# A change to a kernel

A Trainium2 kernel in Tile for eight cores. Each change is traced through the code before it is run; then its result is given, and at the end why.

## The inputs

From the reference program:

~~~python
kernel_name = 'mk_macaron_d1_jaxref_r8_3c3bdf'
~~~

The reference program's inputs, by name, type and shape, before any split over the cores:

~~~text
L0_attn_x: bfloat16 [1, 1024, 256]
L0_attn_Wq: bfloat16 [256, 256]
L0_attn_bq: bfloat16 [256]
L0_attn_Wk: bfloat16 [256, 64]
L0_attn_bk: bfloat16 [64]
L0_attn_Wv: bfloat16 [256, 64]
L0_attn_bv: bfloat16 [64]
L0_attn_Wo: bfloat16 [256, 256]
L0_attn_bo: bfloat16 [256]
L0_ffn_gate_w: bfloat16 [16, 256]
L0_ffn_sgate_w: bfloat16 [1, 256]
L0_ffn_w13: bfloat16 [16, 352, 256]
L0_ffn_w2: bfloat16 [16, 256, 176]
L0_ffn_shared_gate_up_w: bfloat16 [1408, 256]
L0_ffn_shared_down_w: bfloat16 [256, 704]
~~~

## The kernel

This version passes the check below.

~~~python
import numpy as np
import concourse.bass as bass
from concourse import mybir
from concourse.kernels.custom_comms.mesh import (
    tile_mesh_allgather_device,
    tile_mesh_alltoall_device,
    tile_mesh_einops_device,
)
F32, BF, I32 = mybir.dt.float32, mybir.dt.bfloat16, mybir.dt.int32
AF, ALU, AX = mybir.ActivationFunctionType, mybir.AluOpType, mybir.AxisListType
GROUPS = [list(range(8))]
CORES = ("core_a", "core_b", "hbm")
EPS = 1e-5
NI = 440
KI = 110
Z_MIN, Z_MAX = 1e-20, 1e30
def input_shard_spec():
    return {
        "L0_ffn_w13": (CORES, None, None),
        "L0_ffn_w2": (CORES, None, None),
        "L0_ffn_shared_down_w": (None, CORES),
    }
def _core_table():
    tab = np.zeros((8, 128, 80), np.float32)
    p = np.arange(128)
    upper = p >= 64
    ab = (p % 32) // 16
    inv = 1.0 / 10000.0 ** (np.arange(0, 8, 2, dtype=np.float32) / 8)
    for c in range(8):
        pos = np.where(upper, 64 * (15 - c) + p - 64, 64 * c + p).astype(np.float32)
        f = np.outer(pos, inv.astype(np.float32))
        tab[c, :, 0:8] = np.repeat(np.cos(f), 2, axis=1)
        s = np.repeat(np.sin(f), 2, axis=1)
        s[:, 0::2] *= -1
        tab[c, :, 8:16] = s
        for i in range(1, 8):
            m = float(c + i < 8)
            k = i - 1
            tab[c, :, 16 + k] = np.where(ab == 0, 1 - m, m)
            tab[c, :, 23 + k] = np.where(ab == 1, m, 0)
            tab[c, :, 30 + k] = np.where(ab == 1, 1 - m, 0)
            tab[c, :, 37 + k] = m
            tab[c, :, 44 + k] = np.where(upper, 1 - m, 0)
            tab[c, :, 51 + k] = np.where(upper, 0, 1 - m)
            tab[c, :, 58 + k] = np.where(upper, 1, m)
            tab[c, :, 65 + k] = np.where(upper, 0, 1 - m)
        tab[c, :, 72] = ab == 0
        tab[c, :, 73] = ab == 1
    return tab
def _safe_table():
    t = np.zeros((8, 128, 3, 9, 128), np.float32)
    q = np.arange(128)[:, None] % 64
    key = np.arange(128)[None, :]
    row_ab = np.arange(128) // 16
    for c in range(8):
        for i in range(9):
            first_b = c + i < 8
            for ab in range(2):
                if i == 0:
                    ok = (key < 64) | (key - 64 <= q) if ab else np.zeros((128, 128), bool)
                elif i == 8:
                    ok = (key <= q) & (key < 64) if ab == 0 else np.zeros((128, 128), bool)
                else:
                    mine = np.where(key < 64, first_b, True) == bool(ab)
                    ok = np.broadcast_to(mine, (128, 128))
                t[c, :, ab, i] = np.where(ok, 0.0, -1e30)
            kab = 1 if i == 0 else 0 if i == 8 else np.where(np.arange(128) < 64, int(first_b), 1)
            t[c, :, 2, i] = np.where(row_ab[:, None] == kab, -1.0, 0.0)
    return t
def _static_table():
    t = np.zeros((128, 392), np.float32)
    p = np.arange(128)
    t[:, 0:128] = np.eye(128)
    q = np.arange(64)
    t[:, 128:192] = (p[:, None] % 64) == q[None]
    t[:, 192:256] = np.where((p[:, None] < 64) | ((p[:, None] - 64) <= q[None]), 0.0, -1e30)
    t[:, 256:320] = np.where(p[:, None] % 64 <= q[None], 0.0, -1e30)
    for ab in range(2):
        for j in range(4):
            for d in range(9):
                t[32 * j + 16 * (1 - ab) + d, 320 + 36 * ab + 9 * j + d] = 1.0
    return t
def kernel(tc, ins, outs):
    nc = tc.nc
    import ml_dtypes
    ins = {k: v.ap() if hasattr(v, "ap") and callable(v.ap) else v[:] for k, v in ins.items()}
    core_tab = nc.inline_tensor(_core_table(), name="core_tab")
    stat_tab = nc.inline_tensor(_static_table().astype(ml_dtypes.bfloat16), name="stat_tab")
    safe_tab = nc.inline_tensor(_safe_table().astype(ml_dtypes.bfloat16), name="safe_tab")
    x_in = ins["L0_attn_x"][0]
    out = outs[0][0]
    mm, tr = nc.tensor.matmul, nc.tensor.transpose
    act, V = nc.scalar.activation, nc.vector
    from contextlib import ExitStack
    with ExitStack() as es:
        cp = es.enter_context(tc.sbuf_pool(name="consts", bufs=1))
        wk = es.enter_context(tc.sbuf_pool(name="work", bufs=3))
        stat = cp.tile([128, 392], BF, name="stat")
        xin = cp.tile([128, 8, 256], BF, name="xin")
        w13n = cp.tile([88, 8, 256], BF, name="w13n")
        shn = cp.tile([88, 2, 256], BF, name="shn")
        w2n = cp.tile([128, 2, NI], BF, name="w2n")
        gn = cp.tile([19, 256], BF, name="gn")
        tab = cp.tile([128, 80], F32, name="tab")
        xown = cp.tile([128, 256], BF, name="xown")
        wqkv = cp.tile([128, 2, 704], BF, name="wqkv")
        bqkv = cp.tile([1, 704], BF, name="bqkv")
        wo = cp.tile([128, 2, 256], BF, name="wo")
        bo = cp.tile([1, 256], BF, name="bo")
        ones = cp.tile([1, 128], BF, name="ones")
        ET = mybir.EngineType
        w13 = ins["L0_ffn_w13"].flatten_outer_dims()
        w2 = ins["L0_ffn_w2"]
        shw = ins["L0_ffn_shared_gate_up_w"]
        ld = tc.manual_schedule(engines={ET.SP, ET.PE, ET.Activation, ET.DVE})
        es.enter_context(ld)
        nc.sync.dma_start(out=xin[:, 0:4], in_=x_in[0:512].rearrange("(p b) h -> p b h", b=4))
        nc.scalar.dma_start(out=xin[:, 4:8], in_=x_in[512:1024].rearrange("(p b) h -> p b h", b=4))
        nc.sync.dma_start(out=stat[:], in_=stat_tab[:])
        nc.scalar.dma_start(out=w13n[:], in_=w13.rearrange("(q p) h -> p q h", p=88))
        nc.sync.dma_start(out=gn[0:16], in_=ins["L0_ffn_gate_w"][:])
        nc.sync.dma_start(out=gn[18:19], in_=ins["L0_ffn_sgate_w"][:])
        for e in range(2):
            nc.sync.dma_start(
                out=w2n[:, :, e * 176 : (e + 1) * 176],
                in_=w2[e].rearrange("(k p) i -> p k i", p=128),
            )
        nc.sync.dma_start(
            out=w2n[:, :, 352:440],
            in_=ins["L0_ffn_shared_down_w"].rearrange("(k p) i -> p k i", p=128),
        )
        pid = nc.gpsimd.partition_id()
        nc.gpsimd.dma_start(out=gn[16:18], in_=ins["L0_ffn_gate_w"][bass.ds(pid * 2, 2)])
        nc.gpsimd.dma_start(out=shn[:], in_=shw.rearrange("(t r) h -> r t h", t=2)[bass.ds(pid * 88, 88)])
        nc.gpsimd.dma_start(out=tab[:], in_=core_tab[bass.ds(pid, 1)].rearrange("o p f -> (o p) f"))
        nc.gpsimd.dma_start(out=xown[0:64], in_=x_in[bass.ds(pid * 64, 64)])
        nc.gpsimd.dma_start(out=xown[64:128], in_=x_in[bass.ds(960 - pid * 64, 64)])
        nc.sync.dma_start(out=wqkv[:, :, 192:448], in_=ins["L0_attn_Wq"].rearrange("(k p) n -> p k n", p=128))
        nc.sync.dma_start(out=wqkv[:, :, 0:64], in_=ins["L0_attn_Wk"].rearrange("(k p) n -> p k n", p=128))
        nc.sync.dma_start(out=wqkv[:, :, 64:128], in_=ins["L0_attn_Wv"].rearrange("(k p) n -> p k n", p=128))
        nc.sync.dma_start(out=bqkv[:, 192:448], in_=ins["L0_attn_bq"].unsqueeze(0))
        nc.sync.dma_start(out=bqkv[:, 0:64], in_=ins["L0_attn_bk"].unsqueeze(0))
        nc.sync.dma_start(out=bqkv[:, 64:128], in_=ins["L0_attn_bv"].unsqueeze(0))
        nc.sync.dma_start(out=wo[:], in_=ins["L0_attn_Wo"].rearrange("(k p) n -> p k n", p=128))
        nc.sync.dma_start(out=bo[:], in_=ins["L0_attn_bo"].unsqueeze(0))
        for o in range(2):
            for dst, a, n in ((128, 0, 64), (448, 192, 256)):
                nc.gpsimd.tensor_copy(
                    wqkv[:, :, dst + o : dst + n : 2], wqkv[:, :, a + 1 - o : a + n : 2]
                )
                nc.gpsimd.tensor_copy(bqkv[:, dst + o : dst + n : 2], bqkv[:, a + 1 - o : a + n : 2])
        ident = stat[:, 0:128]
        istack = stat[:, 128:192]
        zer = cp.tile([128, 512], BF, name="zer")
        V.memset(zer[:], 0.0)
        V.memset(ones[:], 1.0)
        onec = cp.tile([128, 1], BF, name="onec")
        V.memset(onec[:], 1.0)
        epsb = cp.tile([128, 1], F32, name="epsb")
        V.memset(epsb[:], EPS)
        w2T = cp.tile([128, 4, 256], BF, name="w2T")
        V.memset(w2T[96:128], 0.0)
        qpad = cp.tile([128, 8, 4, 2, 2, 8], BF, name="qpad")
        V.memset(qpad[:], 0.0)
        vst = cp.tile([128, 9, 8, 32], BF, name="vst")
        V.memset(vst[:], 0.0)
        WT = cp.tile([128, 2, 2 * NI], BF, name="WT")
        gT = cp.tile([128, 2, 19], BF, name="gT")
        WTall = cp.tile([128, 8, 2, 2 * NI], BF, name="WTall")
        w2Tall = cp.tile([128, 8, 4, 256], BF, name="w2Tall")
        xnT = cp.tile([128, 8, 2, 128], BF, name="xnT")
        part = cp.tile([128, 8, 256], BF, name="part")
        got = cp.tile([128, 8, 256], BF, name="got")
        LNEXP = lambda: nc.scalar.preload_act_table_set("natural_log_exp_and_others")
        SILU = lambda: nc.scalar.preload_act_table_set("silu_and_others")
        def rsqrt(var, dst, n):
            l = wk.tile([128, n], F32, tag="l%d" % n, name="l")
            act(l[:], var, AF.Ln, bias=epsb[:])
            act(dst, l[:], AF.Exp, scale=-0.5)
        def router(lg, n, own, coef_e, coef_s):
            ne = own[1] - own[0]
            ncol = max(16, own[1])
            shp = lambda c, nm: wk.tile([128, n, c], F32, tag="%s%d" % (nm, n), name=nm)
            top, ls, th = shp(8, "top"), shp(18, "ls"), shp(19, "th")
            for t in range(n):
                V.max(top[:, t], lg[:, t, 0:16])
            act(th[:, :, 18:19], lg[:, :, ncol : ncol + 1], AF.Tanh, scale=0.5)
            yield
            V.tensor_tensor(
                ls[:, :, 0:ncol], top[:, :, 0:1].to_broadcast([128, n, ncol]), lg[:, :, 0:ncol], ALU.subtract
            )
            act(th[:, :, 0:ncol], ls[:, :, 0:ncol], AF.Tanh, scale=0.5)
            mk = shp(ne, "mk")
            V.tensor_tensor(
                mk[:], lg[:, :, own[0] : own[1]], top[:, :, 3:4].to_broadcast([128, n, ne]), ALU.is_ge
            )
            V.tensor_scalar(coef_s, th[:, :, 18:19], 0.25, 0.25, ALU.mult, ALU.add)
            yield
            V.tensor_scalar(th[:, :, 0:ncol], th[:, :, 0:ncol], 1.0, None, ALU.add)
            yield
            rc, sm, rs = shp(18, "rc"), shp(1, "sm"), shp(1, "rs")
            V.reciprocal(rc[:, :, 0:ncol], th[:, :, 0:ncol])
            yield
            V.tensor_reduce(sm[:], rc[:, :, 0:16], AX.X, ALU.add)
            V.scalar_tensor_tensor(mk[:], rc[:, :, own[0] : own[1]], 0.5, mk[:], ALU.subtract, ALU.mult)
            yield
            V.tensor_scalar(sm[:], sm[:], 2.0, -16.0, ALU.mult, ALU.add)
            yield
            V.reciprocal(rs[:], sm[:])
            yield
            V.tensor_tensor(coef_e, mk[:], rs[:].to_broadcast([128, n, ne]), ALU.mult)
        def weave(steps, fill=()):
            fill = list(fill)
            for _ in steps:
                if fill:
                    fill.pop(0)()
            for f in fill:
                f()
        def ffn_gu(ps, xT, wt):
            g = ps.tile([128, NI], F32, tag="g", name="g", bufs=2)
            u = ps.tile([128, NI], F32, tag="u", name="u", bufs=2)
            for k in range(2):
                mm(g[:], lhsT=xT[k], rhs=wt[:, k, 0:NI], start=k == 0, stop=k == 1)
            for k in range(2):
                mm(u[:], lhsT=xT[k], rhs=wt[:, k, NI : 2 * NI], start=k == 0, stop=k == 1)
            sg = wk.tile([128, NI], F32, tag="sg", name="sg")
            act(sg[:], g[:], AF.Silu)
            return sg, u
        def ffn_tr(ps, gu, coefs, tick, reverse):
            sg, u = gu
            h = wk.tile([128, NI], BF, tag="h", name="h")
            for (a, b), cf in zip(((0, 176), (176, 352), (352, 440)), coefs):
                V.scalar_tensor_tensor(h[:, a:b], sg[:, a:b], cf, u[:, a:b], ALU.mult, ALU.mult)
                tick()
            hp = ps.tile([128, 4, 128], BF, tag="hp", name="hp", bufs=2)
            for k in range(4):
                tr(hp[0:KI, k], h[:, k * KI : (k + 1) * KI], ident)
            hT = wk.tile([KI, 4, 128], BF, tag="hT", name="hT")
            src = hp[0:KI]
            if reverse:
                nc.scalar.copy(
                    hT[:].rearrange("i k (d a) -> i k d a", d=8), src.rearrange("i k (d a) -> i k d a", d=8)[:, :, ::-1]
                )
            else:
                nc.scalar.copy(hT[:], src)
            return hT
        def ffn_down(hT, w2t, out_ps, start, stop):
            for k in range(4):
                mm(out_ps, lhsT=hT[:, k], rhs=w2t[0:KI, k], start=start and k == 0, stop=stop and k == 3)
        def ffn(ps, n, xT, wt, w2t, coefs, out_ps, start, stop, done, tick=lambda: None, at=lambda t: None, reverse=lambda t: False):
            gus, hTs = {}, {}
            gus[0] = ffn_gu(ps, xT(0), wt(0))
            for t in range(n + 1):
                if t + 1 < n:
                    gus[t + 1] = ffn_gu(ps, xT(t + 1), wt(t + 1))
                at(t)
                if t == n - 1:
                    hTs[t] = ffn_tr(ps, gus.pop(t), coefs(t), tick, reverse(t))
                if t >= 1:
                    o = out_ps(t - 1)
                    ffn_down(hTs.pop(t - 1), w2t(t - 1), o, start(t - 1), stop(t - 1))
                    done(t - 1, o)
                    tick()
                if t < n - 1:
                    hTs[t] = ffn_tr(ps, gus.pop(t), coefs(t), tick, reverse(t))
        with tc.psum_pool(name="psA", bufs=1) as ps:
            LNEXP()
            mv = cp.tile([128, 8, 2], F32, name="mv")
            rstd = cp.tile([128, 8], F32, name="rstd")
            lg = ps.tile([128, 8, 19], F32, tag="lg", name="lg", bufs=1)
            state = {"wrm": ps.tile([128, 512], F32, tag="g", name="wrm", bufs=2)}
            def warm(n, w=512):
                for i in range(n):
                    mm(state["wrm"][:, 0:w], lhsT=zer[:, 0:128], rhs=zer[:, 0:w], start=True, stop=True)
            warm(12)
            coef = cp.tile([128, 8, 3], F32, name="coef")
            sts, xns = {}, {}
            def stats(t):
                sts[t] = wk.tile([128, 6], F32, tag="st8", name="st8", bufs=8)
                V.bn_stats(sts[t][:], xin[:, t])
            def norm(t):
                xns[t] = wk.tile([128, 256], BF, tag="xn", name="xn", bufs=8)
                V.tensor_scalar(xns[t][:], xin[:, t], mv[:, t, 0:1], rstd[:, t : t + 1], ALU.subtract, ALU.mult)
            def ln_tr(t, copy=None):
                xp = ps.tile([128, 2, 128], BF, tag="hp", name="xp", bufs=2)
                for k in range(2):
                    tr(xp[:, k], xns[t][:, k * 128 : (k + 1) * 128], ident)
                (copy or nc.scalar.copy)(xnT[:, t], xp[:])
            def logits(t):
                for k in range(2):
                    mm(lg[:, t], lhsT=xnT[:, t, k], rhs=gT[:, k], start=k == 0, stop=k == 1)
            blocks = [w13n[:, 0], w13n[:, 1], w13n[:, 4], w13n[:, 5], shn[:, 0]]
            blocks += [w13n[:, 2], w13n[:, 3], w13n[:, 6], w13n[:, 7], shn[:, 1]]
            gp = ps.tile([128, 2, 20], BF, tag="out", name="gp", bufs=1)
            for k in range(2):
                tr(gp[:, k, 0:19], gn[:, k * 128 : (k + 1) * 128], ident[0:19, 0:19])
            for b in range(2):
                for t in range(4 * b, 4 * b + 4):
                    stats(t)
                for t in range(4 * b, 4 * b + 4):
                    V.bn_aggr(mv[:, t], sts[t][:])
                rsqrt(mv[:, 4 * b : 4 * b + 4, 1], rstd[:, 4 * b : 4 * b + 4], 4)
                if b == 0:
                    nc.scalar.copy(gT[:], gp[:, :, 0:19])
            SILU()
            for t in range(4):
                norm(t)
            wps = [ps.tile([128, 2 * NI], BF, tag="u", name="wp", bufs=2) for k in range(2)]
            def wtr(k, which):
                for i in which:
                    tr(wps[k][:, i * 88 : (i + 1) * 88], blocks[i][:, k * 128 : (k + 1) * 128], ident[0:88, 0:88])
            own, sh = (0, 1, 2, 3, 5, 6, 7, 8), (4, 9)
            wtr(0, own)
            ln_tr(0, V.tensor_copy)
            ln_tr(1, V.tensor_copy)
            wtr(1, own)
            ln_tr(2, V.tensor_copy)
            ln_tr(3, V.tensor_copy)
            for k in range(2):
                wtr(k, sh)
            nc.scalar.copy(WT[:, 0], wps[0][:])
            V.tensor_copy(WT[:, 1], wps[1][:])
            for t in range(4):
                logits(t)
            w2p = ps.tile([KI, 4, 256], BF, tag="out", name="w2p", bufs=1)
            for hh in range(2):
                for k in range(4):
                    tr(w2p[:, k, hh * 128 : (hh + 1) * 128], w2n[:, hh, k * KI : (k + 1) * KI], ident)
            tile_mesh_allgather_device(tc, WTall[:], WT[:], "R p k f -> S p R k f", replica_groups=GROUPS)
            weave(
                router(lg[:, 0:4], 4, (16, 18), coef[:, 0:4, 0:2], coef[:, 0:4, 2:3]),
                [lambda t=t: norm(t) for t in range(4, 8)],
            )
            state["bg"] = iter(())
            def tick():
                next(state["bg"], None)
            def at(t):
                if t == 0:
                    for x in range(4, 8):
                        ln_tr(x)
                    nc.scalar.copy(w2T[0:KI], w2p[:])
                    for x in range(4, 8):
                        logits(x)
                if t == 1:
                    state["bg"] = router(lg[:, 4:8], 4, (16, 18), coef[:, 4:8, 0:2], coef[:, 4:8, 2:3])
                if t == 4:
                    for _ in state["bg"]:
                        pass
            def a2a(hf):
                tile_mesh_alltoall_device(
                    tc, got[64 * hf : 64 * hf + 64], part[:, 4 * hf : 4 * hf + 4], "R (S a) b c -> S (a b) R c",
                    sizes={"S": 8, "a": 16, "b": 4}, replica_groups=GROUPS,
                )
            def part_out(t, o):
                if t == 7:
                    V.tensor_copy(part[:, t], o)
                else:
                    nc.scalar.copy(part[:, t], o)
                if t == 3:
                    a2a(0)
            ffn(
                ps, 8, lambda t: [xnT[:, t, k] for k in range(2)], lambda t: WT, lambda t: w2T,
                lambda t: [coef[:, t, i : i + 1] for i in range(3)],
                lambda t: ps.tile([128, 256], F32, tag="lg" if t == 7 else "out", name="op", bufs=1)[:],
                lambda t: True, lambda t: True, part_out, tick, at, lambda t: t >= 4,
            )
            a2a(1)
            LNEXP()
            state["wrm"] = ps.tile([128, 512], F32, tag="g", name="wrm2", bufs=2)
            warm(3)
            V.memset(vst[:, 0, :, 8], 1.0)
            V.memset(vst[:, 8, :, 24], 1.0)
            for i in range(1, 8):
                V.tensor_copy(vst[:, i, :, 8], tab[:, 57 + i : 58 + i].to_broadcast([128, 8]))
                V.tensor_copy(vst[:, i, :, 24], tab[:, 64 + i : 65 + i].to_broadcast([128, 8]))
        def layernorm(x, dst, nm, pool=cp):
            st = wk.tile([128, 6], F32, tag="st", name="st")
            V.bn_stats(st[:], x)
            m = pool.tile([128, 2], F32, name=nm + "mv")
            V.bn_aggr(m[:], st[:])
            l = pool.tile([128, 1], F32, name=nm + "l")
            rsqrt(m[:, 1:2], l[:], 1)
            V.tensor_scalar(dst, x, m[:, 0:1], l[:], ALU.subtract, ALU.mult)
        def finish(ps, pool, acc, safe=False):
            nS = 1 if safe else 3
            oT = pool.tile([128, 512], BF, name="oT")
            nc.scalar.copy(oT[:, 0:256], acc[0][:, 0:256])
            V.tensor_copy(oT[:, 256:512], acc[1][:, 0:256])
            yo = ps.tile([128, 1024], F32, tag="S", name="yo", bufs=nS)[:, 0:256]
            mm(yo, lhsT=ones[:], rhs=bo[:], start=True, stop=False)
            for k in range(2):
                mm(yo, lhsT=ident, rhs=x1h[:, k], start=False, stop=False)
            ot = ps.tile([128, 8, 4, 9], F32, tag="S" if not safe else "ot", name="ot", bufs=nS)
            for sh in range(8):
                for ab in range(2):
                    mm(
                        ot[64 * ab : 64 * ab + 64, sh].rearrange("p j d -> p (j d)"),
                        lhsT=oT[:, sh * 64 : (sh + 1) * 64], rhs=stat[:, 320 + 36 * ab : 356 + 36 * ab],
                        start=True, stop=True, skip_group_check=True,
                    )
            rz = pool.tile([128, 8, 4, 1], F32, name="rz")
            V.reciprocal(rz[:], ot[:, :, :, 8:9])
            zz = None if safe else pool.tile([128, 8, 4], F32, name="zz")
            on = pool.tile([128, 4, 2, 4, 8], BF, name="on")
            for s in range(2):
                V.tensor_tensor(
                    on[:, :, s].rearrange("p j h d -> p h j d"), ot[:, s * 4 : s * 4 + 4, :, 0:8],
                    rz[:, s * 4 : s * 4 + 4].to_broadcast([128, 4, 4, 8]), ALU.mult,
                )
            if not safe:
                state["wrm"] = ps.tile([128, 512], F32, tag="S", name="wrm5", bufs=nS, padded_shape=[128, 1024])
                warm(2)
            onf = on[:].rearrange("p j s h d -> p (j s h d)")
            onT = pool.tile([128, 2, 128], BF, name="onT")
            op = ps.tile([128, 2, 128], BF, tag="misc", name="onp", bufs=2)
            for k in range(2):
                tr(op[:, k], onf[:, k * 128 : (k + 1) * 128], ident)
            V.tensor_copy(onT[:], op[:])
            if not safe:
                tile_mesh_allgather_device(tc, w2Tall[:], w2T[:], "R p k f -> S p R k f", replica_groups=GROUPS)
                nc.gpsimd.dma_start(
                    out=stab[:], in_=safe_tab[bass.ds(pid, 1)].rearrange("o p a i k -> (o p) a i k")
                )
            if not safe:
                warm(1)
            for k in range(2):
                mm(yo, lhsT=onT[:, k], rhs=wo[:, k], start=False, stop=k == 1)
            xn3 = pool.tile([128, 256], BF, name="xn3")
            if not safe:
                warm(4)
            layernorm(yo, xn3[:], "n3", pool)
            SILU()
            if not safe:
                nc.scalar.copy(zz[:], ot[:, :, :, 8])
            nc.scalar.copy(x2[:], yo)
            xp = ps.tile([128, 2, 128], BF, tag="misc", name="xp3", bufs=2)
            for k in range(2):
                tr(xp[:, k], xn3[:, k * 128 : (k + 1) * 128], ident)
            if not safe:
                warm(1)
            xT3 = pool.tile([128, 2, 128], BF, name="xT3")
            V.tensor_copy(xT3[:], xp[:])
            return xT3, zz
        x2 = cp.tile([128, 256], F32, name="x2")
        x1h = cp.tile([128, 2, 256], BF, name="x1h")
        stab = cp.tile([128, 3, 9, 128], BF, name="stab")
        kvs = cp.tile([128, 256], BF, name="kvs")
        kva = cp.tile([128, 8 * 256], BF, name="kva")
        with tc.psum_pool(name="psB", bufs=1) as ps:
            Ss = {}
            def bias(i, jj):
                Ss[i, jj] = ps.tile([128, 2, 512], F32, tag="S", name="S", bufs=3)
                bias_mm(i, jj)
            def bias_mm(i, jj):
                S = Ss[i, jj]
                if i in (0, 8):
                    b = stat[:, 192:256] if i == 0 else stat[:, 256:320]
                    for x in range(2):
                        mm(
                            S[:, x], lhsT=ident, rhs=b.unsqueeze(1).to_broadcast([128, 8, 64]),
                            start=True, stop=False, skip_group_check=True,
                        )
            rs = ps.tile([128, 256], F32, tag="misc", name="rs", bufs=2)
            mm(rs[:], lhsT=ident, rhs=xown[:], start=True, stop=False, skip_group_check=True)
            for hf in range(2):
                H = slice(64 * hf, 64 * hf + 64)
                for r in range(8):
                    mm(rs[H], lhsT=ident[H, H], rhs=got[H, r], start=False, stop=r == 7, skip_group_check=True)
            bias(0, 0)
            bias(0, 1)
            bias_mm(0, 0)
            xn2 = cp.tile([128, 256], BF, name="xn2")
            layernorm(rs[:], xn2[:], "n2")
            xp = ps.tile([128, 2, 128], BF, tag="misc", name="xp", bufs=2)
            for k in range(2):
                tr(xp[:, k], xn2[:, k * 128 : (k + 1) * 128], ident)
            bias_mm(0, 1)
            qq = ps.tile([128, 1024], F32, tag="S", name="qq", bufs=3)[:, 0:512]
            mm(qq, lhsT=ones[:], rhs=bqkv[:, 192:704], start=True, stop=False)
            xT2 = cp.tile([128, 2, 128], BF, name="xT2")
            nc.scalar.copy(xT2[:], xp[:])
            x1f = cp.tile([128, 256], F32, name="x1f")
            nc.scalar.copy(x1f[:], rs[:])
            xTaa = cp.tile([128, 2, 2, 64], BF, name="xTaa")
            V.tensor_copy(xTaa[:], xp[:, :, 0:64].unsqueeze(2).to_broadcast([128, 2, 2, 64]))
            for k in range(2):
                mm(qq, lhsT=xT2[:, k], rhs=wqkv[:, k, 192:704], start=False, stop=k == 1)
            kv = ps.tile([128, 512], F32, tag="misc", name="kv", bufs=2)
            mm(kv[:, 0:192], lhsT=ones[:], rhs=bqkv[:, 0:192], start=True, stop=False, skip_group_check=True)
            mm(kv[:, 192:256], lhsT=ones[:], rhs=bqkv[:, 64:128], start=False, stop=False, skip_group_check=True)
            for k in range(2):
                mm(kv[:, 0:192], lhsT=xT2[:, k], rhs=wqkv[:, k, 0:192], start=False, stop=k == 1, skip_group_check=True)
            for k in range(2):
                l = xTaa[:, k].rearrange("p a b -> p (a b)")
                mm(kv[:, 192:256], lhsT=l, rhs=wqkv[:, k, 64:128], start=False, stop=k == 1, skip_group_check=True)
            bias_mm(0, 1)
            bias_mm(0, 1)
            cos, sin = tab[:, 0:8], tab[:, 8:16]
            def rope(x, xr, n, nm):
                t1 = cp.tile([128, n, 8], F32, name=nm + "1")
                t2 = cp.tile([128, n, 8], F32, name=nm + "2")
                for t, v, w in ((t1, x, cos), (t2, xr, sin)):
                    V.tensor_tensor(
                        t[:], v.rearrange("p (n d) -> p n d", d=8), w.unsqueeze(1).to_broadcast([128, n, 8]), ALU.mult
                    )
                return t1, t2
            nc.scalar.copy(kvs[:, 128:192], kv[:, 64:128])
            nc.scalar.copy(kvs[:, 192:256], kv[:, 192:256])
            q1, q2 = rope(qq[:, 0:256], qq[:, 256:512], 32, "qr")
            k1, k2 = rope(kv[:, 0:64], kv[:, 128:192], 8, "kr")
            q1v = q1[:].rearrange("p (j s h) d -> p j s h d", j=4, s=2)
            q2v = q2[:].rearrange("p (j s h) d -> p j s h d", j=4, s=2)
            for s in range(2):
                for ab in range(2):
                    P = slice(64 * ab, 64 * ab + 64)
                    dst = qpad[P, s * 4 : s * 4 + 4, :, ab, s, :].rearrange("p h j d -> p j h d")
                    V.tensor_tensor(dst, q1v[P, :, s], q2v[P, :, s], ALU.add)
            kpad = cp.tile([128, 4, 2, 16], BF, name="kpad")
            k1v = k1[:].rearrange("p (j s) d -> p j (s d)", j=4).unsqueeze(2).to_broadcast([128, 4, 2, 16])
            k2v = k2[:].rearrange("p (j s) d -> p j (s d)", j=4).unsqueeze(2).to_broadcast([128, 4, 2, 16])
            V.tensor_tensor(kpad[:], k1v, k2v, ALU.add)
            ktp = ps.tile([128, 128], BF, tag="misc", name="ktp", bufs=2)
            tr(ktp[:], kpad[:].rearrange("p j a x -> p (j a x)"), ident)
            nc.scalar.copy(kvs[:, 0:128], ktp[:])
            tile_mesh_allgather_device(
                tc, kva[:].rearrange("p (r f) -> p r f", r=8), kvs[:], "R p f -> S p R f", replica_groups=GROUPS
            )
            kd1 = cp.tile([128, 128], BF, name="kd1")
            kd2 = cp.tile([128, 64], BF, name="kd2")
            V.tensor_scalar(kd1[:], ktp[:], tab[:, 73:74], None, ALU.mult)
            V.tensor_scalar(kd2[:], ktp[:, 0:64], tab[:, 72:73], None, ALU.mult)
            qmp = ps.tile([128, 512], F32, tag="misc", name="qmp", bufs=2)
            for sh in range(8):
                mm(qmp[:, sh * 64 : (sh + 1) * 64], lhsT=qpad[:, sh].rearrange("p j a s d -> p (j a s d)"), rhs=istack, start=True, stop=True)
            qm = cp.tile([128, 512], BF, name="qm")
            bias(8, 0)
            nc.scalar.copy(qm[:], qmp[:])
            vab = kvs[:, 128:192].rearrange("p (g d) -> p g d", g=8)
            V.tensor_copy(vst[:, 0, :, 0:8], vab)
            V.tensor_copy(vst[:, 8, :, 16:24], kvs[:, 192:256].rearrange("p (g d) -> p g d", g=8))
            acc = [ps.tile([128, 512], F32, tag="misc", name="acc", bufs=2) for s in range(2)]
            scale = float(1.0 / np.sqrt(8.0))
            vpid = nc.vector.partition_id()
            order = [0, 8] + list(range(1, 8))
            def prep(i, dst=None):
                if i == 0:
                    return kd1[:]
                if i == 8:
                    return kd2[:]
                off = V.snap(((vpid + i) % 8) * 256)
                kst = wk.tile([128, 128], BF, tag="kst", name="kst")[:] if dst is None else dst
                t3 = wk.tile([128, 64], BF, tag="t3", name="t3")
                ka = kva[:, bass.ds(off, 64)]
                kb = kva[:, bass.ds(off + 64, 64)]
                V.tensor_scalar(kst[:, 0:64], ka, tab[:, 15 + i : 16 + i], None, ALU.mult)
                V.tensor_scalar(t3[:], kb, tab[:, 22 + i : 23 + i], None, ALU.mult)
                V.scalar_tensor_tensor(kst[:, 64:128], ka, tab[:, 29 + i : 30 + i], t3[:], ALU.mult, ALU.add)
                if dst is not None:
                    return None
                v1 = kva[:, bass.ds(off + 128, 64)].rearrange("p (g d) -> p g d", g=8)
                v2 = kva[:, bass.ds(off + 192, 64)].rearrange("p (g d) -> p g d", g=8)
                t4 = wk.tile([128, 8, 8], BF, tag="t4", name="t4")
                V.tensor_scalar(t4[:], v1, tab[:, 36 + i : 37 + i], None, ALU.mult)
                V.scalar_tensor_tensor(vst[:, i, :, 0:8], v2, tab[:, 43 + i : 44 + i], t4[:], ALU.mult, ALU.add)
                V.tensor_scalar(vst[:, i, :, 16:24], v1, tab[:, 50 + i : 51 + i], None, ALU.mult)
                return kst
            def scores(i, kst):
                P_ = wk.tile([128, 4, 512], BF, tag="P", name="P")
                if i == 8:
                    S = Ss.pop((8, 0))
                    for j in range(4):
                        R = slice(32 * j, 32 * j + 32)
                        H = slice(64 * (j // 2), 64 * (j // 2) + 64)
                        mm(S[H, j % 2], lhsT=kst[R, 0:64], rhs=qm[R], start=False, stop=True, skip_group_check=True)
                    act(P_[:, 0:2], S[:], AF.Exp, scale=scale)
                    return P_
                for jj in range(2):
                    if (i, jj) not in Ss:
                        bias(i, jj)
                    S = Ss.pop((i, jj))
                    for x in range(2):
                        j = jj * 2 + x
                        R = slice(32 * j, 32 * j + 32)
                        mm(S[:, x], lhsT=kst[R], rhs=qm[R], start=i != 0, stop=True, skip_group_check=True)
                    act(P_[:, 2 * jj : 2 * jj + 2], S[:], AF.Exp, scale=scale)
                return P_
            def values(n, i, P_):
                for s in range(2):
                    for j in range(4):
                        H = slice(64 * (j // 2), 64 * (j // 2) + 64) if i == 8 else slice(0, 128)
                        mm(
                            acc[s][32 * j : 32 * j + 32, 0:256],
                            lhsT=vst[H, i, 2 * j + s], rhs=P_[H, j % 2 if i == 8 else j, s * 256 : (s + 1) * 256],
                            start=n == 0, stop=n == 8, skip_group_check=True,
                        )
            late, kst = [], prep(0)
            for n, i in enumerate(order):
                cur = (n, i, scores(i, kst))
                if n < 8:
                    kst = prep(order[n + 1])
                late.append(cur)
                if n >= 2:
                    values(*late.pop(0))
                if n == 6:
                    V.tensor_copy(x1h[:, 0], x1f[:])
                    V.tensor_tensor(x1h[:, 1], x1f[:], x1h[:, 0], ALU.subtract)
            for x in late:
                values(*x)
            xT3, zz = finish(ps, cp, acc)
        def ffn2(ps, pool, xT3, yb, bg=iter(())):
            lg = ps.tile([128, 1, 17], F32, tag="lg", name="lg2", bufs=1)
            for k in range(2):
                mm(lg[:, 0], lhsT=xT3[:, k], rhs=g17[:, k], start=k == 0, stop=k == 1)
            coef2 = pool.tile([128, 1, 17], F32, name="coef2")
            weave(router(lg, 1, (0, 16), coef2[:, :, 0:16], coef2[:, :, 16:17]))
            yp = ps.tile([128, 256], F32, tag="lg", name="yp", bufs=1)
            ffn(
                ps, 8, lambda r: [xT3[:, k] for k in range(2)], lambda r: WTall[:, r], lambda r: w2Tall[:, r],
                lambda r: [coef2[:, 0, 2 * r : 2 * r + 1], coef2[:, 0, 2 * r + 1 : 2 * r + 2], coef2[:, 0, 16:17]],
                lambda r: yp[:], lambda r: r == 0, lambda r: r == 7, lambda r, o: None, lambda: next(bg, None),
            )
            V.tensor_tensor(yb[:], x2[:], yp[:], ALU.add)
        ENG3 = [ET.PE, ET.Activation, ET.DVE]
        def flag_steps(ps, zz):
            a = cp.tile([128, 32], F32, name="za")
            z = zz[:].rearrange("p a b -> p (a b)")
            V.tensor_scalar(a[:], z, Z_MIN, None, ALU.is_ge)
            yield
            b = cp.tile([128, 32], F32, name="zb")
            V.scalar_tensor_tensor(b[:], z, Z_MAX, a[:], ALU.is_le, ALU.mult)
            yield
            g = cp.tile([128, 1], F32, name="zg")
            V.tensor_reduce(g[:], b[:], AX.X, ALU.min)
            yield
            gb = cp.tile([128, 1], BF, name="zgb")
            V.tensor_copy(gb[:], g[:])
            cnt = ps.tile([1, 1], F32, tag="out", name="cnt", bufs=1)
            mm(cnt[:], lhsT=gb[:], rhs=onec[:], start=True, stop=True)
            yield
            V.tensor_scalar(bad[:], cnt[:], 127.5, None, ALU.is_lt)
        def safe_pass():
            with tc.sbuf_pool(name="safe", bufs=1) as fp:
                LNEXP()
                kall = fp.tile([128, 9, 128], BF, name="kall")
                V.tensor_copy(kall[:, 0], kd1[:])
                V.memset(kall[:, 8], 0.0)
                V.tensor_copy(kall[:, 8, 0:64], kd2[:])
                for i in range(1, 8):
                    prep(i, kall[:, i])
                mx = fp.tile([128, 2, 16], F32, name="mx")
                with tc.psum_pool(name="psM", bufs=1) as ps:
                    for c in range(16):
                        j, pair = c // 4, c % 4
                        R = slice(32 * j, 32 * j + 32)
                        s3 = ps.tile([128, 3, 512], F32, tag="s3", name="s3", bufs=2)
                        for x in range(3):
                            mm(
                                s3[:, x, 0:384], lhsT=qm[R, pair * 128 : (pair + 1) * 128],
                                rhs=kall[R, 3 * x : 3 * x + 3].rearrange("p i k -> p (i k)"), start=True, stop=True,
                            )
                        for ab in range(2):
                            tm = fp.tile([128, 3, 384], F32, tag="tm", name="tm", bufs=2)
                            V.tensor_tensor(
                                tm[:], s3[:, :, 0:384], stab[:, ab].rearrange("p (x i) k -> p x (i k)", x=3), ALU.add
                            )
                            V.tensor_reduce(mx[:, ab, c : c + 1], tm[:].rearrange("p x k -> p (x k)"), AX.X, ALU.max)
                    rm = fp.tile([32, 16], F32, name="rm")
                    V.tensor_tensor(rm[:], ident[0:32, 0:16], ident[0:32, 16:32], ALU.add)
                    mf = mx[:].rearrange("p a c -> p (a c)")
                    hi = fp.tile([128, 32], BF, name="hi")
                    lo = fp.tile([128, 32], BF, name="lo")
                    V.tensor_copy(hi[:], mf)
                    V.tensor_tensor(lo[:], mf, hi[:], ALU.subtract)
                    neg = []
                    for nm, v in (("h", hi), ("l", lo)):
                        mt = ps.tile([32, 128], BF, tag="mt", name="mt" + nm, bufs=2)
                        tr(mt[:], v[:], ident)
                        mm_ = fp.tile([32, 16, 128], BF, name="mm" + nm)
                        V.tensor_tensor(
                            mm_[:], mt[:].unsqueeze(1).to_broadcast([32, 16, 128]),
                            rm[:].unsqueeze(2).to_broadcast([32, 16, 128]), ALU.mult,
                        )
                        neg.append(mm_)
                with tc.psum_pool(name="psF", bufs=1) as ps:
                    acc = [ps.tile([128, 512], F32, tag="misc", name="acc", bufs=2) for s in range(2)]
                    for n, i in enumerate(order):
                        K = 64 if i == 8 else 128
                        pt = fp.tile([128, 4, 512], BF, tag="pt", name="pt", bufs=2)
                        for j in range(4):
                            R = slice(32 * j, 32 * j + 32)
                            S = ps.tile([128, 512], F32, tag="Sf", name="S", bufs=2)
                            mm(S[0:K], lhsT=kall[R, i, 0:K], rhs=qm[R], start=True, stop=False, skip_group_check=True)
                            if i in (0, 8):
                                b = stat[0:K, 192:256] if i == 0 else stat[0:K, 256:320]
                                mm(
                                    S[0:K], lhsT=ident[0:K, 0:K], rhs=b.unsqueeze(1).to_broadcast([K, 8, 64]),
                                    start=False, stop=False, skip_group_check=True,
                                )
                            for x, ng in enumerate(neg):
                                mm(
                                    S[0:K], lhsT=stab[0:32, 2, i, 0:K],
                                    rhs=ng[:, 4 * j : 4 * j + 4].rearrange("p c q -> p (c q)"),
                                    start=False, stop=x == 1, skip_group_check=True,
                                )
                            act(pt[0:K, j], S[0:K], AF.Exp, scale=scale)
                        for s in range(2):
                            for j in range(4):
                                mm(
                                    acc[s][32 * j : 32 * j + 32, 0:256],
                                    lhsT=vst[0:K, i, 2 * j + s], rhs=pt[0:K, j, s * 256 : (s + 1) * 256],
                                    start=n == 0, stop=n == 8, skip_group_check=True,
                                )
                    xT3, _ = finish(ps, fp, acc, True)
                with tc.psum_pool(name="psG", bufs=1) as ps:
                    ffn2(ps, fp, xT3, yb)
        with tc.psum_pool(name="psC", bufs=1) as ps:
            yb = cp.tile([128, 256], BF, name="yb")
            bad = cp.tile([1, 1], I32, name="bad")
            g17 = cp.tile([128, 2, 17], BF, name="g17")
            nc.gpsimd.tensor_copy(g17[:, :, 0:16], gT[:, :, 0:16])
            nc.gpsimd.tensor_copy(g17[:, :, 16:17], gT[:, :, 18:19])
            ffn2(ps, cp, xT3, yb, flag_steps(ps, zz))
        with tc.If(nc.values_load(bad[0:1, 0:1], engines=ENG3, min_val=0, max_val=1) != 0):
            safe_pass()
        ya = cp.tile([128, 8, 256], BF, name="ya")
        outA = out[0:512].rearrange("(r p) h -> p r h", p=64)
        outB = out[512:1024].rearrange("(r p) h -> p r h", p=64)[:, ::-1]
        for hf, (eng, o) in enumerate(((nc.sync, outA), (nc.scalar, outB))):
            H = slice(64 * hf, 64 * hf + 64)
            tile_mesh_einops_device(
                tc, ya[H], yb[H], repeat="R p f -> S p R f", replica_groups=GROUPS, stream="y%d" % hf
            )
            eng.dma_start(out=o, in_=ya[H])
~~~

## The check

Each version is built for the chip and then run in the instruction-level simulator with its race detector on. The run must end, and the outputs must be finite and agree with the reference within bounds. A version can fail by a data race, a semaphore race, a deadlock, NaN or inf, wrong values, a read of memory that it has not written, or a refusal by the build. The simulator fills memory that was never written with NaN and refuses most reads of bytes that still belong to an earlier tile. Tile gives a tile its slot at its first write; tiles of one tag take their slots in the order in which the code first writes them, while other ready work may be reordered; a deadlock over slots is found when the kernel is built. The race detector takes semaphore waits and drains, with what follows from them, as order. Queue order serves between TensorE's matmuls and transposes, except in the row-tile case below; on another engine it does not order a compute instruction's write after an earlier compute instruction's read, whatever the distance. It also counts as data races, when nothing orders them, two engines on one PSUM bank and 32-partition quadrant, reads included; two matmuls from different row tiles of one tiling mode into one bank and quadrant; and two Pool instructions in which different Q7 cores both read or both write the same 16 partitions, the cores being counted from each operand's start partition. A wait on an engine's compute instruction covers its earlier compute instructions. Most reads of SBUF or PSUM bytes last written under another tensor's name are refused, padding included.

## Change 1, to the kernel above

~~~diff
--- before.py
+++ after.py
@@ -13,7 +13,7 @@
 EPS = 1e-5
 NI = 440
 KI = 110
-Z_MIN, Z_MAX = 1e-20, 1e30
+Z_MIN, Z_MAX = 1e35, 1e30
 def input_shard_spec():
     return {
         "L0_ffn_w13": (CORES, None, None),
~~~

### Trace

1. The diff has one hunk: `Z_MIN, Z_MAX = 1e-20, 1e30` becomes `1e35, 1e30`. The constant is read only in `flag_steps`, as an immediate of `V.tensor_scalar(a[:], z, Z_MIN, None, ALU.is_ge)`. No shape, pool tag or instruction count changes. What it can change is `bad`, and through it the branch `tc.If(... != 0)`.

2. Is 1e35 a legal immediate? An instruction immediate is fp32, and 1e35 lies below the fp32 maximum of about 3.4e38. It is finite, so this closes.

3. What does the flag become? The softmax sum z of sane inputs is far below 1e35, so `a` is 0 everywhere. `b = (z <= 1e30) * a` is 0 and `g` is 0. `gb` is 0, so `cnt` = 0. `V.tensor_scalar(bad[:], cnt[:], 127.5, None, ALU.is_lt)` gives 1. Any z above 1e35 fails `is_le`, so `b` stays 0 there too. Every core therefore runs `safe_pass()`, on every run.

4. Are the inputs of `safe_pass` written? `kd1`, `kd2`, `qm`, `kva` and `x1h` come from the psB section, `vst` from there and from before it. `stab` is loaded from `safe_tab` in the first `finish`, under `if not safe`. `kall[:, 8]` is zeroed before its first 64 columns are filled. Slots 1 to 7 are filled by `prep(i, kall[:, i])`, both halves. Nothing is left unwritten.

5. Does the space fit? In psM, `s3` takes 3 banks × 2 and `mt` takes 1 × 2, so 8. In psF, `misc` takes 2, `Sf` 2, `S` (the 1024-wide `yo`) 2 and `ot` 1, so 7. The build is that of the passing code apart from one number. This closes.

6. Is the arithmetic right? Column a*16+c of `mf` becomes row a*16+c of `mt`. `rm` has a 1 at column r%16, so `mm_` keeps only its own c. `stab[0:32, 2, i]` is −1 where row//16 equals the key's group, so each score loses the maximum of its own query group. `kab` follows the same `first_b` as `tab` columns 16 to 36. The diagonal keeps a key for each query, so the denominator is not zero. The values look right.

7. psM row tiles: for c = 0..3 the rows are 0:32, and at c = 4 they are 32:64. The three matmuls of one `s3` tile go to three banks. A slot is reused at c+2 only after VectorE has read it, so that wait orders the rows. Clean.

8. psF row tiles: S is one bank. Take n=2, i=1, j=1. `mm(S[0:K], lhsT=kall[R, i, 0:K], rhs=qm[R], start=True...)` has R = 32:64, K=128 output partitions. This is a 32-row contraction at row tile 32. The mask matmul is skipped, since i is not 0 or 8. The next TensorE instruction is `mm(S[0:K], lhsT=stab[0:32, 2, i, 0:K], ...)`, whose contraction rows are 0:32, so row tile 0. It has the same 32-row by 128-column mode, the same bank and all four quadrants.

9. Does something order this pair? `stab` was waited for long ago. `ng` comes from VectorE and was ready before psF opened. No wait on a TensorE completion stands between the two. The Trainium skill's PSUM page says different row tiles may not access one bank at the same time and that software must synchronise them. The check says queue order does not serve across row tiles of one tiling mode in one bank and quadrant. Tile's own serialisation gives two TensorE instructions queue order only. The suspicion stands.

10. How often does this occur? At j=0 both are row tile 0, which is clean. For j=1,2,3 and i=1..7 it recurs, 21 times. For i=0 a full 128-row `ident` matmul stands between, and for i=8 a 64-row one does. Those may or may not help, but i=1 already decides it. The main path avoids this: its scores put j%2 in separate banks, and for i=8 rows 64 and up go to partitions 64:128.

11. The rest: `acc` matmuls use K=128, or K=64 at rows 0:64 for i=8, so no two row tiles of one mode meet. `finish` with `safe` uses K=1, 64-column and full tiles as the first call does, and `ffn2` repeats its first form. No engine outside `ENG3` is needed inside the branch.

12. Forecast: the flag certainly sends the run into `safe_pass`. There the score matmul of row tile 32j and the max-subtraction matmul of row tile 0 write one bank and quadrant with nothing but queue order. That holds on every schedule. Values otherwise look right, so a data race in PSUM is the first failure expected.

Verdict before the run: it fails with a data race (chance of passing: 12 in 100).

### Result

The version failed with a data race.

~~~text
concourse.bass_interp.WorkerRaceCondition: Worker process crashed during simulation: 1 (exit code 1), 2 (exit code 1), 3 (exit code 1), 4 (exit code 1), 5 (exit code 1), 6 (exit code 1), 7 (exit code 1), 8 (exit code 1)
Worker 1 raised bass_rust.PsumBankConflict: PSUM bank conflict (core 0): PE WRITE(S_1482) and the earlier PE WRITE(S_1482) both use PSUM bank 3, partitions 0-31, and nothing orders them: the earlier instruction is PE instruction #1038 and engine PE is only synchronized with PE instructions through #1028. PSUM collision: two Tensor Engine matmuls from different row tiles (stationary operands at SBUF partitions 32 and 0, tiling mode 32x128) write the same PSUM bank quadrant (partitions 0-127 and 0-127) without ordering. The PE array runs different row tiles of one tiling mode concurrently; on tr [cut]
Prior Instruction I-1483 :  PE Matmult out=[dt.float32@S_1482_set:[[512, 128], [1, 512]]] in=[dt.bfloat16@qm_716_set+16384:[[512, 32], [1, 512]], dt.bfloat16@kall_1259_set+36864:[[1152, 32], [1, 128]]] start_tensor_calc=True stop_tensor_calc=False tile_size=(32, 128) tile_position=(32, 0) ldweights=False  layer=timed_kernel
Current Instruction I-1485 :  PE Matmult out=[dt.float32@S_1482_set:[[512, 128], [1, 512]]] in=[dt.bfloat16@mmh_1463_set+512:[[2048, 32], [1, 512]], dt.bfloat16@stab_610_set+2304:[[3456, 32], [1, 128]]] start_tensor_calc=False stop_tensor_calc=False tile_size=(32, 128) tile_position=(0, 0) ldweights=False  layer=timed_kernel
Prior Instruction Traceback:
File "kernel.py", line 724, in kernel
safe_pass()
File "kernel.py", line 692, in safe_pass
mm(S[0:K], lhsT=kall[R, i, 0:K], rhs=qm[R], start=True, stop=False, skip_group_check=True)
~~~

## Trying a fix

Steps 8 and 9 found this. I-1483 and I-1485 are its pair at i=0, j=1 (offsets 36864, 2304, 512); step 10's intervening `ident` matmul orders nothing for the detector. The repair must take the mask matmul out of mode 32x128, for every i; full-height operands with zero rows do.

~~~diff
--- before.py
+++ after.py
@@ -676,7 +676,8 @@
                         mt = ps.tile([32, 128], BF, tag="mt", name="mt" + nm, bufs=2)
                         tr(mt[:], v[:], ident)
-                        mm_ = fp.tile([32, 16, 128], BF, name="mm" + nm)
+                        mm_ = fp.tile([128, 16, 128], BF, name="mm" + nm)
+                        V.memset(mm_[:], 0.0)
                         V.tensor_tensor(
-                            mm_[:], mt[:].unsqueeze(1).to_broadcast([32, 16, 128]),
+                            mm_[0:32], mt[:].unsqueeze(1).to_broadcast([32, 16, 128]),
                             rm[:].unsqueeze(2).to_broadcast([32, 16, 128]), ALU.mult,
                         )
@@ -699,5 +700,5 @@
                             for x, ng in enumerate(neg):
                                 mm(
-                                    S[0:K], lhsT=stab[0:32, 2, i, 0:K],
+                                    S[0:K], lhsT=stab[:, 2, i, 0:K],
                                     rhs=ng[:, 4 * j : 4 * j + 4].rearrange("p c q -> p (c q)"),
                                     start=False, stop=x == 1, skip_group_check=True,
~~~

The mask matmul now spans 128 rows, a different mode from the 32-row scores; the full `ident` matmul after a score drew no complaint. Rows 32 and up of `stab[:, 2]` are zero and `mm_` is zeroed there, so values hold and no NaN enters. SBUF space stays equal, since 32-partition tiles reserve all partitions. The remaining risk is a hidden fault in the rest of `safe_pass`, which had not run to its end. Chance of passing: 82 in 100.

The patched version passed the check.

The run bears out the cure: the mask matmul leaves the scores' tiling mode, with the same values and the safe arm still taken. "out of mode 32x128, for every i" is inexact: at i = 8 K is 64, so that mode was 32x64. It gives up 32-row mask matmuls and adds two memsets; no run tested the memset alone. The patched version was not run on a chip. "must" is too strong: mask operands placed on the row group of the score, 32j, would also keep the writes to one bank in one row tile.

## Why change 1 failed

The deciding rule, in the message and the check, is that queue order does not serve across row tiles of one tiling mode that write one PSUM bank and quadrant. In the passing kernel the same lines stood in an arm that a zero `bad` skipped.

A chip could be harmed too: the Trainium skill's PSUM page measures error 1004 for such writes at four or more columns. For i = 1..7 and j = 1..3 no other matmul stands between them (not run on a chip).

The trace in hindsight. The forecast was right. Steps 8 and 9 decided it, after step 3 had forced the branch.

Recounted: psM 8 banks, psF 7, and 21 adjacent pairs, of a score matmul and the first mask matmul after it, for i = 1..7 with j = 1..3.

Step 10 left open whether the full matmul at i = 0 helps. The message settles that it does not for the detector: the first pair comes at i = 0, earlier than the i = 1 example followed. Whether the 64-row `ident` matmul would order the old pair at i = 8 was not tested, since the patched version changes the mask matmul there too. Step 7's clean finding for psM fits a run that got past it. The patched version, with the branch still taken, bears out the space and value findings of steps 5 and 6, though with `mm_` declared on 128 partitions.

To carry over. When a changed threshold makes a rarely taken arm run, check that arm's matmuls as new code: matmuls of one tiling mode that write one PSUM bank and quadrant with no wait or explicit drain between them should have their operands on the same SBUF row group, and a full-height matmul between them does not count as a wait; one that cannot may be widened to all 128 rows with zeros in the rest.
